# A change to a kernel

A Trainium2 kernel in raw Bass. Each change is traced through the code before it is run; then its result is given, and at the end why.

## The inputs

From the reference program:

~~~python
kernel_name = 'mk_gnn_preln_d1_gnn_r8_57709c'
_drawn_inputs = setup_inputs
def setup_inputs(seed: int=0):
    np.random.seed(seed)
    _w = jnp.asarray
    def _rec_inputs():
        import jax
        import jax.numpy as jnp
        _gk = jax.random.key(seed)
        x = -0.0003713 + 1 * jax.random.normal(jax.random.fold_in(_gk, 1), (12500, 128), jnp.float32)
        src = jax.random.randint(jax.random.fold_in(_gk, 2), (200000,), 0, 12500, jnp.int32)
        dst = jax.random.randint(jax.random.fold_in(_gk, 3), (200000,), 0, 12500, jnp.int32)
        _o = jnp.argsort(dst, stable=True)
        src = src[_o]
        dst = dst[_o]
        return (x, src, dst)
    x, src, dst = _rec_inputs()
    def _L0_gnn_setup():
        import jax, jax.numpy as jnp
        import numpy as np
        N, E, D, H = (12500, 75000, 128, 512)
        key = jax.random.key(seed)
        ks = jax.random.split(key, 9)
        s = 0.05
        return {'z': jax.random.normal(ks[0], (N, D), dtype=jnp.float32), 'edge_index': jax.random.randint(ks[1], (2, E), 0, N, dtype=jnp.int64), 'Wg': jax.random.normal(ks[2], (D, D), dtype=jnp.float32) * s, 'Ws': jax.random.normal(ks[3], (D, D), dtype=jnp.float32) * s, 'bg': jnp.zeros((D,), dtype=jnp.float32), 'W1': jax.random.normal(ks[4], (D, H), dtype=jnp.float32) * s, 'b1': jnp.zeros((H,), dtype=jnp.float32), 'W2': jax.random.normal(ks[5], (H, H), dtype=jnp.float32) * s, 'b2': jnp.zeros((H,), dtype=jnp.float32), 'W3': jax.random.normal(ks[6], (H, D), dtype=jnp.float32) * s, 'b3': jnp.zeros((D,), dtype=jnp.float32)}
    _L0_gnn_all = _L0_gnn_setup()
    _L0_gnn_in = {k: v for k, v in _L0_gnn_all.items() if k in ('Wg', 'Ws', 'bg', 'W1', 'b1', 'W2', 'b2', 'W3', 'b3')}
    del _L0_gnn_all
    return {'x': x, 'src': src, 'dst': dst, 'L0_gnn_Wg': _L0_gnn_in['Wg'], 'L0_gnn_Ws': _L0_gnn_in['Ws'], 'L0_gnn_bg': _L0_gnn_in['bg'], 'L0_gnn_W1': _L0_gnn_in['W1'], 'L0_gnn_b1': _L0_gnn_in['b1'], 'L0_gnn_W2': _L0_gnn_in['W2'], 'L0_gnn_b2': _L0_gnn_in['b2'], 'L0_gnn_W3': _L0_gnn_in['W3'], 'L0_gnn_b3': _L0_gnn_in['b3']}
def setup_inputs(seed=0):
    import zlib
    import numpy as np
    out = dict(_drawn_inputs(seed))
    spreads = {'L0_gnn_bg': (0.0, 0.1),
     'L0_gnn_b1': (0.0, 0.1),
     'L0_gnn_b2': (0.0, 0.1),
     'L0_gnn_b3': (0.0, 0.1)}
    factors = {}
    for name, (base, spread) in spreads.items():
        noise = np.random.default_rng([zlib.crc32(name.encode()), seed]).standard_normal(out[name].shape)
        drawn = base * np.exp(spread * noise) if base else spread * noise
        out[name] = jnp.asarray(drawn.astype(out[name].dtype))
    for name, factor in factors.items():
        out[name] = (out[name] * factor).astype(out[name].dtype)
    return out
~~~

## The kernel

This version passes the check below. Parts that the changes do not touch are left out, as marked.

~~~python
from contextlib import ExitStack
import numpy as np
import concourse.bass as bass
from concourse import mybir
ALU = mybir.AluOpType
ACT = mybir.ActivationFunctionType
AX = mybir.AxisListType
F32 = mybir.dt.float32
F16 = mybir.dt.float16
# ... lines 10 to 16 stand in the diff
RW = 258
EARLY_STEPS = 2
BLK = 256
SUB = 128
W = 19
REACH = 21
PB = 31
PERIOD_STEPS = (4, 2, 4) * 6
UT = 36
UCH = 4
CT = UT // UCH
PIECE = 6
WIDEST = 7
WSLOTS = 4
PAIRS_BETWEEN = (1, 1, 2, 1, 1, 2, 1, 2, 1, 1, 2, 1, 1, 2, 1, 2)
ARENA = 29638
SCALE = 1024.0
FAR = 32.0
EPS = 1e-5
def at(eng, sem, value):
    if not isinstance(value, int) or value > 0:
        eng.wait_ge(sem, value)
def wait_alone(eng, sem, value, passed):
    eng.wait_ge(sem, value)
    eng.sem_inc(passed)
def gnn_program(nc, x, src, dst, Wg, Ws, bg, W1, b1, W2, b2, W3, b3, out):
    N, D = x.shape
    E = src.shape[0]
    H = W1.shape[1]
    HC = H // P
    NT = BLK // P
    TILES = -(-E // P)
    BLOCKS = -(-N // BLK)
    SUBS = BLOCKS * NT
# ... lines 51 to 53 left out
    CHUNK = P * ROWS
    CHUNKS = N // CHUNK
    REST = N - CHUNKS * CHUNK
    RP, RR = REST // 2, 2
    TC = CHUNKS + 1
# ... lines 59 to 66 left out
    HI = 8 * CHUNKS + 1
# ... lines 68 to 70 left out
    NP = len(PIECES)
    UT0 = PB * BLK * E // (N * P) - 20
    UC = IC * P - UT0
    assert D == P and ROWS == 2 * GT and UNITS == len(PERIOD_STEPS) and STEPS == EARLY_STEPS + sum(PERIOD_STEPS) and REST <= 2 * P
# ... lines 75 to 90 left out
    PLACE = {m: k for k, m in enumerate(ORDER)}
    assert sorted(ORDER) == list(range(BLOCKS))
    with ExitStack() as ctx:
        def sb(name, shape, dt):
            return ctx.enter_context(nc.sbuf_tensor(name, shape, dt))
        def sem(name):
            return ctx.enter_context(nc.semaphore(name))
        table = nc.dram_tensor("h_table", (N, 2 * D), F16, kind="Internal").ap()
        codes_dram = nc.dram_tensor("unit_codes", (HI, P), F16, kind="Internal").ap()
        wg = sb("wg", [P, D], F32)
        ws = sb("ws", [P, D], F32)
        w1 = sb("w1", [P, H], F32)
        w2 = sb("w2", [P, HC, H], F32)
        w3 = sb("w3", [P, HC, D], F32)
        bgc = sb("bgc", [P, 1], F32)
        b1c = sb("b1c", [P, HC], F32)
        b2c = sb("b2c", [P, HC], F32)
        b3c = sb("b3c", [P, 1], F32)
        outT = sb("outT", [P, BLK], F32)
        ident = sb("ident", [P, P], F32)
        ident16 = sb("ident16", [P, P], F16)
        iota = sb("iota", [P, BLK], F32)
        ones32 = sb("ones32", [1, P], F32)
        ones16 = sb("ones16", [P, P], F16)
# ... lines 115 to 121 stand in the diff
        before16 = sb("before16", [P, P], F16)
        eps = sb("eps", [P, 1], F32)
        primed = sb("primed", [P, 1], F32)
        dense = sb("dense", [P, (2 * HC + 3) * BLK + NT * D], F32)
        ring = sb("ring", [P, RING * RW], F16)
        ring_tiles = ring[:].rearrange("p (t w) -> p t w", w=RW)
        STAGED = 2 * IC * P
        stage = ring[:, 0:2 * STAGED].bitcast(I32).rearrange("p (k c e) -> p k c e", k=2, c=IC)
        stage_rows = ring[:, 0:2 * STAGED].bitcast(I32).rearrange("p (k e) -> p k e", k=2)
        stagef = ring[:, RING * RW - 2 * STAGED:].bitcast(F32).rearrange("p (k c e) -> p k c e", k=2, c=IC)
        idx_all = sb("idx_all", [P, IC * P], I32)
        dst_all = sb("dst_all", [P, IC * P], F32)
        idx_by_chunk = idx_all[:].rearrange("p (q c) -> p c q", c=IC)
# ... lines 135 to 140 stand in the diff
        general_idx = sb("general_idx", [P, 1], I32)
        counts = sb("counts", [P, SUBS], F32)
        total = sb("total", [P, 1], F32)
        weight = sb("weight", [P, 2], F32)
        sub_share = sb("sub_share", [P, 2], F32)
        high_part = sb("high_part", [P, 2, D], F32)
        unit_weight = sb("unit_weight", [P, NT], F32)
        unit_share = sb("unit_share", [P, NT], F32)
        unit_high = high_part
        mean_rows = sb("mean_rows", [P, MEAN_BUFS + NT, D], F32)
        group_all = sb("group_all", [P, UC], F16)
        code_all = sb("code_all", [P, UC], F16)
        inside = sb("inside", [P, UT], F32)
        outside = sb("outside", [P, UT], F32)
        earlier_sum = outside
        group16 = sb("group16", [P, 2 * UT], F16)
        carry16 = sb("carry16", [P, HG], F16)
        q_sb = sb("q_sb", [P, P], F32)
        qd = sb("qd", [P, HI], F32)
        qlT = sb("qlT", [P, P], F16)
        general = sb("general", [1, 1], I32)
        xin = sb("xin", [P, CHUNKS * ROWS + RR, D], F32)
        tab = xin[:].bitcast(F16)
        arena = sb("arena", [P, ARENA], F16)
# ... lines 165 to 168 left out
        A_OHR = A_PAY + 2 * UT * HI
# ... lines 170 to 183 left out
        hval = arena[:, A_OHR:A_OHR + 4 * ROWS * (D + 2)].bitcast(F32).rearrange("p (s r d) -> p s r d", s=2, r=ROWS)
        SPLIT = 2 * UC
        split = [arena[:, k * SPLIT:(k + 1) * SPLIT].bitcast(I32) for k in range(8)]
        norm = arena[:, 0:4 * ROWS * 13].bitcast(F32)
        stats = norm[:, 0:12 * ROWS].rearrange("p (s r k) -> p s r k", s=2, k=6)
        pair_sums = norm[:, 12 * ROWS:16 * ROWS].rearrange("p (s r k) -> p s r k", s=2, k=2)
        apart, variance = (norm[:, k * ROWS:(k + 2) * ROWS].rearrange("p (s r) -> p s r", s=2) for k in (16, 18))
        sdev, scale, shift = (norm[:, k * ROWS:(k + 2) * ROWS].rearrange("p (s r) -> p s r", s=2) for k in (20, 22, 24))
        onehot = sb("onehot", [P, 2, W, P], F16)
        mask = onehot[:].rearrange("p b j w -> p (b j w)")[:, 0:TILES]
        tblk = sb("tblk", [P, 3, NT, 2 * D], F16)
        xblk = sb("xblk", [P, 3, NT, D], F32)
        SLOTS = 3
        h2T = dense[:, 0:HC * BLK].rearrange("p (c n) -> p c n", c=HC)
        h3T = dense[:, HC * BLK:2 * HC * BLK].rearrange("p (c n) -> p c n", c=HC)
        hownT, meanT, h1T = (dense[:, (2 * HC + k) * BLK:(2 * HC + k + 1) * BLK] for k in range(3))
        preT = dense[:, 2 * HC * BLK:(2 * HC + 2) * BLK]
        count = arena[:, 0:2 * BLK].bitcast(F32)
        share = arena[:, 2 * BLK:4 * BLK].bitcast(F32)
        oblk = dense[:, (2 * HC + 3) * BLK:].rearrange("p (t d) -> p t d", t=NT)
        banks = ctx.enter_context(nc.psum_tensor("banks", [P, 8, 512], F32))
# ... lines 205 to 225 left out
        begun_ps = banks[0:1, 6, 0:P]
# ... lines 227 to 231 left out
        dst_in = sem("dst_in")
        stage_padded = sem("stage_padded")
        stage_cast = sem("stage_cast")
        ident_zero = sem("ident_zero")
        ident_ready = sem("ident_ready")
        iota_ready = sem("iota_ready")
        consts_ready = sem("consts_ready")
        turned = sem("turned")
        idx_turned = sem("idx_turned")
        dst_turned = sem("dst_turned")
        first_spread = sem("first_spread")
        mask_ready = sem("mask_ready")
        begun_ready = sem("begun_ready")
        begun_turned = sem("begun_turned")
        reach_ready = sem("reach_ready")
        lead_ready = sem("lead_ready")
        total_ready = sem("total_ready")
        verdict_turned = sem("verdict_turned")
        general_ready = sem("general_ready")
        x_in = [sem(f"x_in{s}") for s in range(TC)]
        stats_done = sem("stats_done")
        spread_done = sem("spread_done")
        moments_done = sem("moments_done")
        sdev_ready = sem("sdev_ready")
# ... lines 256 to 262 stand in the diff
        issuing = sem("issuing")
        dve_passed = sem("dve_passed")
        gathered = [sem(f"gathered{s}") for s in range(RG)]
        rel_held = sem("rel_held")
        base_made = sem("base_made")
        split_done = sem("split_done")
        unit_placed = sem("unit_placed")
        hits_ready = sem("hits_ready")
        group_count_ready = sem("group_count_ready")
        carry_done = sem("carry_done")
        carry_taken = sem("carry_taken")
        oh_pay_ready = sem("oh_pay_ready")
        halves_counted = sem("halves_counted")
        earlier_ready = sem("earlier_ready")
        picked_ready = sem("picked_ready")
        rank_ready = sem("rank_ready")
        oh_rank_ready = sem("oh_rank_ready")
        q_done = sem("q_done")
        q_ready = sem("q_ready")
        qd_held = sem("qd_held")
        qT_done = sem("qT_done")
        qlT_ready = sem("qlT_ready")
        codes_out = sem("codes_out")
        codes_in = sem("codes_in")
        wide_ready = sem("wide_ready")
# ... lines 288 to 320 left out
        gen_idx_ready = sem("gen_idx_ready")
        gen_gathered = sem("gen_gathered")
        gen_counting = sem("gen_counting")
        pe_passed = sem("pe_passed")
        gen_onehot = sem("gen_onehot")
        gen_seg = sem("gen_seg")
        gen_moved = sem("gen_moved")
        x_chunk = x[0:CHUNKS * CHUNK, :].rearrange("(c p r) d -> c p r d", p=P, r=ROWS)
        t_chunk = table[0:CHUNKS * CHUNK, :].rearrange("(c p r) d -> c p r d", p=P, r=ROWS)
        x_rest = x[CHUNKS * CHUNK:N, :].rearrange("(p r) d -> p r d", r=RR)
        t_rest = table[CHUNKS * CHUNK:N, :].rearrange("(p r) d -> p r d", r=RR)
        def ring_column(slot):
            if isinstance(slot, int):
                return ring[:, slot * RW:slot * RW + 2 * D + 1]
            return ring[:, bass.ds(slot * RW, 2 * D + 1)]
        def window_slot(q, lead, j):
            if q == 0:
                return j
            first = window_first(q) % RING + j
            if first + REACH < RING:
                return lead + first
            if first >= RING:
                return lead + (first - RING)
            return (lead + first) & (RING - 1)
        def chunk_rows(c):
# ... lines 346 to 353 stand in the diff
        def over_blocks(eng, step):
            step(0, 0)
            with eng.Fori(1, BLOCKS - 1) as m:
                step(m, m)
            step(BLOCKS - 1, BLOCKS - 1)
        def again_over_blocks(eng, step):
            with eng.Fori(0, BLOCKS - 1) as m:
                step(m, m + BLOCKS)
            step(BLOCKS - 1, 2 * BLOCKS - 1)
        def over_all_tiles(eng, m, step):
            step(0, m * TILES + 1)
            with eng.Fori(1, TILES - 1) as t:
                step(t, m * TILES + t + 1)
            step(TILES - 1, (m + 1) * TILES)
        def is_general(eng):
            eng.wait_ge(general_ready, 1)
            return eng.value_load(general[0:1, 0:1], min_val=0, max_val=1) > 0
        def block_rows(m):
            if isinstance(m, int) and m == BLOCKS - 1:
                left = N - m * BLK
                return [(t, min(P, left - t * P)) for t in range(NT) if left > t * P]
            return None
        def width(m):
            return N - m * BLK if isinstance(m, int) and m == BLOCKS - 1 else BLK
# ... lines 378 to 385 left out
        def _(sp):
            for c in range(CHUNKS):
                sp.dma_start(xin[:, c * ROWS:(c + 1) * ROWS], x_chunk[c]).then_inc(x_in[c], 16)
            sp.dma_start(xin[0:RP, CHUNKS * ROWS:CHUNKS * ROWS + RR], x_rest).then_inc(x_in[CHUNKS], 16)
# ... lines 390 to 397 left out
            for c in range(TC):
                p, rows, _held = chunk_rows(c)
                sp.wait_ge(pair_ready, c + 1)
                sp.dma_start(t_chunk[c] if c < CHUNKS else t_rest, tab[0:p, c * ROWS:c * ROWS + rows]
# ... lines 402 to 405 left out
            def rows(dram, m, t, n):
# ... lines 407 to 409 left out
            def held(buf, t, n):
                return buf if n == BLK else buf[0:n, t]
            def load_table(m, slot, tsem):
                for t, n, inc in parts_of(m):
                    sp.dma_start(held(tblk[:, slot], t, n), rows(table, m, t, n)).then_inc(tsem, inc)
            def load_x(m, slot, xsem):
                for t, n, inc in parts_of(m):
                    sp.dma_start(held(xblk[:, slot], t, n), rows(x, m, t, n)).then_inc(xsem, inc)
            def store_block(m, k):
                sp.wait_ge(oblk_ready, k + 1)
                for t, n, inc in parts_of(m):
                    sp.dma_start(rows(out, m, t, n), held(oblk, t, n)).then_inc(out_in, inc)
# ... lines 422 to 451 left out
                    finish_block(PLACE[m])
                if n < UNITS - 1:
                    spread_codes(n + 1)
                finish_block(PLACE[blocks[-1]])
            finish_block(LAST_UNIT)
            finish_block(LAST_POOL)
            repeat = is_general(sp)
            sp.wait_ge(out_in, 16 * NT * BLOCKS)
            with sp.If(repeat):
                again_over_blocks(sp, again)
                sp.wait_ge(out_in, 2 * 16 * NT * BLOCKS)
        @block.gpsimd
        def _(pool):
            nc.gpsimd.memset(ident[:], 0.0).then_inc(ident_zero, 1)
            pool.wait_ge(ident_zero, 1)
            nc.gpsimd.affine_select(out=ident[:], in_=ident[:], compare_op=ALU.not_equal, fill=1.0, base=0,
                                    pattern=[[-1, P]], channel_multiplier=1).then_inc(ident_ready, 1)
            nc.gpsimd.iota(iota[:], pattern=[[1, BLK]], base=0, channel_multiplier=0,
                           allow_small_or_imprecise_dtypes=True).then_inc(iota_ready, 1)
            pool.wait_ge(ident_ready, 1)
            nc.gpsimd.tensor_copy(ident16[:], ident[:]).then_inc(ident_ready, 1)
            nc.gpsimd.iota(threshold[:], pattern=[[0, 1]], base=0, channel_multiplier=SUB,
                           allow_small_or_imprecise_dtypes=True).then_inc(iota_ready, 1)
            nc.gpsimd.iota(base_tab[:, 0:STEPS], pattern=[[SUB, STEPS]], base=0, channel_multiplier=0,
# ... lines 476 to 483 stand in the diff
            def gather_group(g):
                for j in range(GT):
                    nc.gpsimd.indirect_dma_start(
                        out=ring_tiles[:, g % RG * GT + j, 0:2 * D], out_offset=None, in_=table,
                        in_offset=bass.IndirectOffsetOnAxis(ap=idx_all[:, g * GT + j:g * GT + j + 1], axis=0),
                    ).then_inc(gathered[g % RG], 16)
            for pair in range(GROUPS // 2):
                if pair >= RG // 2:
                    wait_alone(pool, seg_done, pair - 2, issuing)
                gather_group(2 * pair)
                gather_group(2 * pair + 1)
            wait_alone(pool, seg_done, GROUPS // 2 - 2, issuing)
            gather_group(GROUPS - 1)
            with pool.If(is_general(pool)):
                def gather_tile(t, n):
                    wait_alone(pool, gen_idx_ready, n, issuing)
                    nc.gpsimd.indirect_dma_start(
                        out=ring_tiles[:, 0, 0:2 * D], out_offset=None, in_=table,
                        in_offset=bass.IndirectOffsetOnAxis(ap=general_idx[:, 0:1], axis=0),
                    ).then_inc(gen_gathered, 16)
                with pool.Fori(0, BLOCKS) as m:
                    pool.sem_inc(gen_counting)
                    over_all_tiles(pool, m, gather_tile)
                    wait_alone(pool, gen_seg, (m + 1) * TILES, issuing)
                    pool.inc_swdge_sem([gen_gathered], [16 * TILES], mode="sub")
        @block.tensor
        def _(pe):
# ... lines 511 to 526 left out
            nc.tensor.matmul(begun_ps, begun[:], ident[:], start=True, stop=True).then_inc(begun_turned, 1)
            def begin_sums(s):
                at(pe, mean_done, s)
                for g in range(2 * s + 1 if s else 0, 2 * s + 3):
                    pe.wait_ge(gathered[g % RG], 16 * GT * (g // RG + 1))
# ... lines 532 to 535 left out
            def sum_tiles(s, lead, tiles):
                for j in tiles:
                    mm = nc.tensor.matmul(main_ps[:, 0:2 * D + 1], onehot[:, s % 2, j, :],
# ... lines 539 to 545 left out
            def turn_own(slot):
                for t in range(NT):
                    for half in range(2):
                        mm = nc.tensor.matmul(own_ps[:, t * P:(t + 1) * P], tblk[:, slot, t, half * D:(half + 1) * D],
# ... lines 550 to 580 left out
            def gather_pairs(n, pairs):
                for pr in pairs:
# ... lines 583 to 585 left out
                    for g in range(2 * pr, min(2 * pr + 2, HI)):
# ... lines 587 to 593 left out
                        rows = P if g < HI - 1 else RP
                        to = unit_ps[pr % 2][:, g % 2 * 2 * D:(g % 2 + 1) * 2 * D]
                        for j in range(2):
                            mm = nc.tensor.matmul(to, wide_l[0:rows, piece % WSLOTS, k, j, :], tab[0:rows, 2 * g + j, :],
                                                  start=(j == 0), stop=(j == 1))
                    mm.then_inc(pair_done, 1)
            def sum_unit(n, pieces, last=False):
                for p in pieces:
# ... lines 602 to 607 left out
                    for g in range(lo, hi):
                        for h in range(NT):
                            mm = nc.tensor.matmul(unit_ps[h][:, 0:2 * D + 1],
                                                  wide[:, (NP + p) % WSLOTS, g - lo, h * P:(h + 1) * P],
                                                  unit_msgs[:, g, 0:2 * D + 1], start=(g == 0), stop=(g == HI - 1))
# ... lines 613 to 662 left out
            def general_sums(m):
                wait_alone(pe, gen_counting, m + 1, pe_passed)
                def sum_tile(t, n):
# ... lines 666 to 670 left out
                    for half in range(2):
                        nc.tensor.matmul(gen_sum_ps, ring_tiles[:, 0, half * D:(half + 1) * D], to_nodes,
# ... lines 673 to 743 left out
                    place_chunk(n + 1, 1)
                    lead = None
                    def beside_third(slot):
                        nonlocal lead
                        if slot == 3:
                            lead = begin_sums(steps[3])
                        if slot >= 4:
                            sum_tiles(steps[3], lead, some(W, 12, slot - 4))
                    layer3(third, kt, beside_third)
                else:
                    kt = k + 1
                    def beside_short(slot):
                        if slot == 9:
                            place_chunk(n + 1, 0)
                            place_chunk(n + 1, 1)
                    layer3(unit, kt, beside_short)
                layer4(kt)
                place_chunk(n + 1, 2)
                place_chunk(n + 1, 3)
                turn_out(kt)
                turn_codes(n + 1)
                sum_unit(n, range(NP - 2))
                turn(PLACE[PERIODS[n + 1][1][0]])
                sum_unit(n, range(NP - 2, NP))
            pe.wait_ge(dst_turned, TB)
# ... lines 769 to 774 stand in the diff
            turn_codes(0)
            for s in range(EARLY_STEPS):
                segment(s)
            turn(0)
            for n in range(UNITS):
                period(n)
            layer1(BLOCKS - 1, LAST_UNIT)
            turn_out(LAST_UNIT - 1)
            layer2(BLOCKS - 1, LAST_UNIT)
            last_layers(BLOCKS - 1, LAST_UNIT)
            segment(STEPS - 1)
            turn_out(LAST_UNIT)
            turn(LAST_POOL)
            layer1(PB - 1, LAST_POOL)
            pe.wait_ge(total_ready, 1)
            nc.tensor.matmul(verdict_ps, total[:], ones_col[:], start=True, stop=True).then_inc(verdict_turned, 1)
            layer2(PB - 1, LAST_POOL)
            last_layers(PB - 1, LAST_POOL)
            turn_out(LAST_POOL)
            with pe.If(is_general(pe)):
                with pe.Fori(0, BLOCKS - 1) as m:
                    general_sums(m)
                    dense_block(m, m + BLOCKS)
                general_sums(BLOCKS - 1)
                dense_block(BLOCKS - 1, 2 * BLOCKS - 1)
        @block.scalar
        def _(act):
            for k, (a, s) in enumerate(((src, src_in), (dst, dst_in))):
                act.wait_ge(stage_padded, k + 1)
                act.dma_start(stage_rows[0:FULLQ, k], a[0:E - ODD].rearrange("(q e) -> q e", e=STRIP)).then_inc(s, 16)
                act.dma_start(stage_rows[FULLQ:FULLQ + 1, k, 0:ODD], a[E - ODD:E].rearrange("(q e) -> q e", q=1)
                              ).then_inc(s, 16)
            def norm_sdev(c):
                s = c % 2
                p, rows, _held = chunk_rows(c)
                act.wait_ge(moments_done, c + 1)
                nc.scalar.activation(sdev[0:p, s, 0:rows], variance[0:p, s, 0:rows], ACT.Sqrt,
                                     bias=eps[0:p, 0:1], scale=1 / (D * SCALE ** 2)).then_inc(sdev_ready, 1)
            def norm_scale(c):
                s = c % 2
                p, rows, held = chunk_rows(c)
# ... lines 816 to 827 stand in the diff
                for k, s in enumerate((src_in, dst_in)):
                    act.wait_ge(s, 32)
                    nc.scalar.copy(stagef[:, k], stage[:, k]).then_inc(stage_cast, 1)
            def take_dst():
                for q in range(TB):
                    n = min(4, IC - 4 * q)
                    act.wait_ge(turned, TB + q + 1)
                    nc.scalar.copy(dst_by_chunk[:, 4 * q:4 * q + n],
                                   turn_ps[TB + q][:, 0:n * P].rearrange("p (c q) -> p c q", c=n)).then_inc(dst_turned, 1)
                act.wait_ge(dst_turned, TB)
            act.wait_ge(consts_ready, 1)
            nc.scalar.activation(primed[:], eps[:], ACT.Sqrt)
            norm_sdev(0)
            for c in range(TC):
                if 0 < c < TC - 1:
                    norm_sdev(c + 1)
                norm_scale(c)
                if c == 0:
                    norm_sdev(1)
                if c == 1:
                    cast_stage()
                if c == TC - 3:
                    take_dst()
            act.wait_ge(weights_in, 16 * 9)
            def take_rows(k):
# ... lines 853 to 882 left out
            def take_pairs(n, pairs):
                for pr in pairs:
# ... lines 885 to 888 left out
                    nc.scalar.copy(unit_msgs[:, 2 * pr:2 * pr + wide_of, 0:2 * D],
                                   unit_ps[pr % 2][:, 0:wide_of * 2 * D].rearrange("p (g d) -> p g d", d=2 * D)
# ... lines 891 to 969 left out
        def _(dve):
# ... lines 971 to 977 left out
            def norm_stats(c):
                s = c % 2
                p, rows, held = chunk_rows(c)
                dve.wait_ge(x_in[c], 16)
                for r in range(rows):
                    ins = nc.vector.bn_stats(stats[0:p, s, r], held[0:p, r])
                ins.then_inc(stats_done, 1)
                dve.wait_ge(stats_done, c + 1)
                halves = [stats[0:p, s, 0:rows, k:k + 2] for k in (1, 4)]
                nc.vector.tensor_tensor(pair_sums[0:p, s, 0:rows], halves[0], halves[1], ALU.add)
                nc.vector.tensor_tensor(apart[0:p, s, 0:rows], halves[0][:, :, 0], halves[1][:, :, 0], ALU.subtract
                                        ).then_inc(spread_done, 1)
                dve.wait_ge(spread_done, 2 * c + 1)
                nc.vector.scalar_tensor_tensor(out=variance[0:p, s, 0:rows], in0=apart[0:p, s, 0:rows], scalar=D / 4.0,
                                               in1=apart[0:p, s, 0:rows], op0=ALU.mult, op1=ALU.mult).then_inc(spread_done, 1)
                dve.wait_ge(spread_done, 2 * c + 2)
                nc.vector.tensor_tensor(variance[0:p, s, 0:rows], variance[0:p, s, 0:rows], pair_sums[0:p, s, 0:rows, 1], ALU.add
                                        ).then_inc(moments_done, 1)
            def norm_shift(c):
                s = c % 2
                p, rows, held = chunk_rows(c)
                dve.wait_ge(sdev_ready, c + 1)
                nc.vector.reciprocal(scale[0:p, s, 0:rows], sdev[0:p, s, 0:rows]).then_inc(scale_done, 1)
                dve.wait_ge(scale_done, c + 1)
                nc.vector.scalar_tensor_tensor(out=shift[0:p, s, 0:rows], in0=pair_sums[0:p, s, 0:rows, 0],
# ... lines 1003 to 1020 stand in the diff
                    dve.wait_ge(turned, q + 1)
                    nc.vector.tensor_copy(idx_by_chunk[:, 4 * q:4 * q + n],
                                          turn_ps[q][:, 0:n * P].rearrange("p (c q) -> p c q", c=n)).then_inc(idx_turned, 1)
                dve.wait_ge(idx_turned, TB)
            def count_ring():
                dve.wait_ge(turned, 2 * TB)
                nc.vector.memset(ring_tiles[:, :, 2 * D:2 * D + 1], 1.0)
            def make_bases():
                dve.wait_ge(iota_ready, 5)
                nc.vector.tensor_copy(iota16[:], iota[:, 0:P])
                nc.vector.tensor_scalar(node16[:], iota[:], 1.0, None, ALU.add)
                nc.vector.tensor_scalar(code_ptr[:, 0:1], threshold[:], 1.0 / SUB, 1.0, ALU.mult, ALU.add
                                        ).then_inc(base_made, 1)
                dve.wait_ge(base_made, 1)
                nc.vector.tensor_scalar(code_ptr[:, 1:2], code_ptr[:, 0:1], float(P), None, ALU.add)
                nc.vector.memset(group16[:, 0:UT], -1.0)
                nc.vector.memset(carry16[:], 0.0)
                nc.vector.tensor_scalar(before16[:], node16[:, 0:P], code_ptr[:, 0:1], None, ALU.is_gt
                                        ).then_inc(base_made, 1)
                dve.wait_ge(base_made, 2)
            def take_windows():
                dve.wait_ge(first_spread, 1)
                dve.wait_ge(iota_ready, 5)
                nc.vector.tensor_scalar(mask, first_ps, threshold[:, 0:1], None, ALU.is_lt).then_inc(mask_ready, 1)
                dve.wait_ge(mask_ready, 1)
# ... lines 1046 to 1052 stand in the diff
                dve.wait_ge(reach_ready, 2)
                nc.vector.tensor_scalar(unit_row[:], unit_reach[:], float(UC - UT), None, ALU.min
                                        ).then_inc(lead_ready, 1)
                nc.vector.tensor_scalar(lead_row[:], reach_row, 0.0, float(REACH), ALU.max, ALU.min
                                        ).then_inc(lead_ready, 1)
# ... lines 1058 to 1063 stand in the diff
                nc.vector.tensor_scalar(row, sources, 15, 1, ALU.bitwise_and, ALU.logical_shift_right)
                nc.vector.tensor_scalar(late, sources, CHUNKS * CHUNK, 0, ALU.subtract, ALU.max)
                nc.vector.tensor_scalar(odd, sources, 1, 7, ALU.bitwise_and, ALU.logical_shift_left)
                nc.vector.tensor_scalar(part, sources, 4, P - 1, ALU.logical_shift_right, ALU.bitwise_and
                                        ).then_inc(split_done, 1)
                dve.wait_ge(split_done, 1)
                nc.vector.tensor_scalar(half, late, 1, None, ALU.logical_shift_right)
                nc.vector.tensor_scalar(tenth, late, 4, None, ALU.logical_shift_right)
                nc.vector.tensor_tensor(high, high, row, ALU.add)
                nc.vector.tensor_tensor(code, odd, part, ALU.add).then_inc(split_done, 1)
                dve.wait_ge(split_done, 2)
                nc.vector.tensor_scalar(group_all[:], high, HI - 1, None, ALU.min)
                nc.vector.tensor_tensor(row, half, tenth, ALU.subtract).then_inc(split_done, 1)
                dve.wait_ge(split_done, 3)
                nc.vector.scalar_tensor_tensor(out=code_all[:], in0=code, scalar=1.0, in1=row, op0=ALU.add, op1=ALU.add
                                               ).then_inc(split_done, 1)
                dve.wait_ge(split_done, 4)
            def spread_onehot(s, dsts):
                b = s % 2
                held = rel_ps[:, b]
                at(dve, onehot_ready, s - 1)
                nc.vector.tensor_scalar(held, dsts, base_tab[:, s:s + 1], None, ALU.subtract).then_inc(rel_held, 1)
                dve.wait_ge(rel_held, s + 1)
                nc.vector.tensor_tensor(onehot[:, b], iota16[:].unsqueeze(1).to_broadcast([P, W, P]),
                                        held.unsqueeze(2).to_broadcast([P, W, P]), ALU.is_equal
# ... lines 1089 to 1098 left out
            def finish(s):
                b = s % 2
                high, low, number = main_ps[:, 0:D], main_ps[:, D:2 * D], main_ps[:, 2 * D:2 * D + 1]
# ... lines 1102 to 1108 left out
                nc.vector.tensor_scalar(high_part[:, b], high, sub_share[:, b:b + 1], None, ALU.mult
# ... lines 1110 to 1113 left out
                nc.vector.scalar_tensor_tensor(out=mean_rows[:, s % MEAN_BUFS], in0=low, scalar=sub_share[:, b:b + 1],
                                               in1=high_part[:, b], op0=ALU.mult, op1=ALU.add).then_inc(mean_done, 1)
            def place_edges(n):
# ... lines 1117 to 1120 left out
                nc.vector.tensor_scalar(place_ps[:, 2], dst_all[:, bass.ds(lead + UT0, UT)],
                                        base_tab[:, (n + PB) * NT:(n + PB) * NT + 1], -FAR, ALU.subtract, ALU.max
# ... lines 1123 to 1127 left out
                nc.vector.scalar_tensor_tensor(out=outside[:], in0=place_ps[:, 2], scalar=float(BLK) + FAR, in1=inside[:],
                                               op0=ALU.min, op1=ALU.subtract).then_inc(unit_placed, 1)
                dve.wait_ge(unit_placed, 4 * n + 3)
                nc.vector.scalar_tensor_tensor(out=group_of, in0=outside[:], scalar=512.0,
                                               in1=group_all[:, bass.ds(lead, UT)], op0=ALU.mult, op1=ALU.add
# ... lines 1133 to 1139 left out
            def count_groups(n):
                half, quarter = UT // 2, UT // 4
                at(dve, carry_done, n)
                nc.vector.tensor_tensor(group_count, hits[:, 0:half], hits[:, half:UT], ALU.add).then_inc(halves_counted, 1)
                dve.wait_ge(halves_counted, n + 1)
                nc.vector.tensor_tensor(group_count[:, 0:quarter], group_count[:, 0:quarter], group_count[:, quarter:half], ALU.add
                                        ).then_inc(group_count_ready, 1)
            def count_earlier(n):
# ... lines 1148 to 1152 left out
                nc.vector.tensor_tensor(earlier[:, 0:half], earlier[:, 0:half], earlier[:, half:UT], ALU.add
                                        ).then_inc(earlier_ready, 1)
                dve.wait_ge(earlier_ready, 4 * n + 2)
                nc.vector.tensor_tensor(earlier[:, 0:quarter], earlier[:, 0:quarter], earlier[:, quarter:half], ALU.add
                                        ).then_inc(earlier_ready, 1)
                dve.wait_ge(earlier_ready, 4 * n + 3)
                nc.vector.tensor_reduce(earlier_sum[:], earlier[:, 0:quarter].rearrange("p d t -> p t d"), AX.X, ALU.add
                                        ).then_inc(earlier_ready, 1)
            def load_edges(n):
                at(dve, wide_ready, 2 * NP * (n - 1) + NP)
                for k in range(2):
                    ins = nc.vector.tensor_tensor(oh_pay[:, :, k], hits[:, :, 0:HI],
                                                  place_ps[:, 1 + k].unsqueeze(2).to_broadcast([P, UT, HI]), ALU.mult)
                ins.then_inc(oh_pay_ready, 1)
                dve.wait_ge(oh_pay_ready, n + 1)
            def rank_edges(n):
                dve.wait_ge(carry_taken, n + 1)
                nc.vector.tensor_tensor(hits, hits, carry16[:].unsqueeze(1).to_broadcast([P, UT, HG]), ALU.mult
                                        ).then_inc(picked_ready, 1)
                dve.wait_ge(picked_ready, 2 * n + 1)
                nc.vector.tensor_tensor(hits[:, :, 0:HG // 2], hits[:, :, 0:HG // 2], hits[:, :, HG // 2:HG], ALU.add
                                        ).then_inc(picked_ready, 1)
                dve.wait_ge(picked_ready, 2 * n + 2)
                nc.vector.tensor_reduce(rank_ps, hits[:, :, 0:HG // 2], AX.X, ALU.add).then_inc(rank_ready, 1)
                dve.wait_ge(rank_ready, 2 * n + 1)
                dve.wait_ge(earlier_ready, 4 * n + 4)
                nc.vector.tensor_tensor(rank_ps, rank_ps, earlier_sum[:], ALU.add).then_inc(rank_ready, 1)
# ... lines 1180 to 1193 left out
            def match_codes(n, pieces):
                for p in pieces:
# ... lines 1196 to 1199 left out
                    for j in range(2):
                        ins = nc.vector.tensor_scalar(wide_l[:, p % WSLOTS, 0:hi - lo, j, :],
                                                      codes[:, lo * P:hi * P].rearrange("p (g w) -> p g w", w=P),
                                                      code_ptr[:, j:j + 1], None, ALU.is_equal)
                    ins.then_inc(wide_ready, 1)
            def match_nodes(n, pieces):
                for p in pieces:
                    lo, hi = PIECES[p]
                    take_wide(n, NP + p)
                    for g in range(lo, hi):
                        ins = nc.vector.tensor_scalar(wide[:, (NP + p) % WSLOTS, g - lo], node16[:], qd[:, g:g + 1], None,
                                                      ALU.is_equal)
                    ins.then_inc(wide_ready, 1)
# ... lines 1213 to 1217 left out
            def finish_unit(n):
                dve.wait_ge(sum_done, NP * (n + 1))
                for h in range(NT):
                    high, low, number = (unit_ps[h][:, 0:D], unit_ps[h][:, D:2 * D], unit_ps[h][:, 2 * D:2 * D + 1])
# ... lines 1222 to 1227 left out
                    nc.vector.tensor_scalar(unit_high[:, h], high, unit_share[:, h:h + 1], None, ALU.mult
# ... lines 1229 to 1232 left out
                    nc.vector.scalar_tensor_tensor(out=mean_rows[:, MEAN_BUFS + h], in0=low, scalar=unit_share[:, h:h + 1],
                                                   in1=unit_high[:, h], op0=ALU.mult, op1=ALU.add
                                                   ).then_inc(unit_mean_done, 1)
            def mean(m, k, total, number):
                w = width(m)
                nc.vector.tensor_scalar(count[:, 0:w], number[:, 0:w], 1.0, SCALE, ALU.max, ALU.mult
# ... lines 1239 to 1242 left out
                nc.vector.tensor_tensor(meanT[:, 0:w], total[:, 0:w], share[:, 0:w], ALU.mult
# ... lines 1244 to 1248 left out
            def add_residual(k, slot):
                dve.wait_ge(l4_done, k + 1)
                at(dve, out_in, 16 * NT * k)
                nc.vector.tensor_tensor(oblk[:], out_ps, xblk[:, slot], ALU.add).then_inc(oblk_ready, 1)
# ... lines 1253 to 1284 left out
                spread_ranks(n + 1, range(2))
                residual(k)
                step(steps[1])
                match_nodes(n, [0, 1])
                if len(steps) == 4:
                    match_nodes(n, [2, 3])
                    if n:
                        residual(k + 1)
                    step(steps[2])
                    spread_ranks(n + 1, range(2, UCH))
                    step(steps[3])
                    residual(PLACE[blocks[-1]])
                else:
                    spread_ranks(n + 1, range(2, UCH))
                    residual(PLACE[blocks[-1]])
                    match_nodes(n, [2, 3])
                match_nodes(n, [4, 5, 6, 7])
                take_nodes(n + 1)
                match_codes(n + 1, range(WSLOTS - 1))
                finish_unit(n)
                match_codes(n + 1, [WSLOTS - 1])
            norm_stats(0)
            norm_shift(0)
            for c in range(TC):
                if c < TC - 1:
# ... lines 1310 to 1319 stand in the diff
            split_sources()
            take_leads()
            nc.vector.memset(unit_msgs[:, :, 2 * D:2 * D + 1], 1.0).then_inc(base_made, 1)
            nc.vector.tensor_copy(iota_ps, iota[:, 0:HG]).then_inc(base_made, 1)
            dve.wait_ge(base_made, 4)
            place_edges(0)
            count_groups(0)
            count_earlier(0)
            make_onehot(0)
            load_edges(0)
            rank_edges(0)
            spread_ranks(0, range(UCH))
            make_onehot(1)
            take_nodes(0)
            match_codes(0, range(WSLOTS))
            for s in range(EARLY_STEPS):
                step(s)
            for n in range(UNITS):
                period(n)
            step(STEPS - 1)
            dve.wait_ge(unit_mean_done, NT * UNITS)
            dve.wait_ge(mean_done, STEPS)
            nc.vector.tensor_reduce(total[:], counts[:], AX.X, ALU.add).then_inc(total_ready, 1)
            residual(LAST_UNIT)
            dve.wait_ge(verdict_turned, 1)
            nc.vector.tensor_scalar(general[:], verdict_ps, float(E), None, ALU.not_equal).then_inc(general_ready, 1)
            residual(LAST_POOL)
            with dve.If(is_general(dve)):
                def spread_tile(t, n):
                    nc.vector.tensor_copy(general_idx[:, 0:1], idx_all[:, bass.ds(t, 1)]).then_inc(gen_idx_ready, 1)
                    nc.vector.tensor_scalar(onehot[:, 0, 0:NT, :].rearrange("p t w -> p (t w)"), iota[:],
# ... lines 1351 to 1353 left out
                def general_block(m, k):
# ... lines 1355 to 1357 left out
                    nc.vector.tensor_scalar(dst_all[:], dst_all[:], float(BLK), None, ALU.subtract
# ... lines 1359 to 1378 left out
~~~

## The check

Each version is built for the chip and then run in the instruction-level simulator with its race detector on. The run must end, and the outputs must be finite and agree with the reference within bounds. A version can fail by a data race, a semaphore race, a deadlock, NaN or inf, wrong values, a read of memory that it has not written, or a refusal by the build. The simulator fills memory that was never written with NaN and refuses most reads of bytes that still belong to an earlier tile.

## Change 1, to the kernel above

~~~diff
--- before.py
+++ after.py
@@ -10,7 +10,6 @@
 I32 = mybir.dt.int32
 P = 128
 ROWS = 16
-DVE_ROWS = 2
 GT = 8
 RG = 8
 RING = RG * GT
@@ -115,7 +114,6 @@
         ones_col = sb("ones_col", [P, 1], F32)
         threshold = sb("threshold", [P, 1], F32)
         base_tab = sb("base_tab", [P, SUBS], F32)
-        first_row = sb("first_row", [1, SUBS], F32)
         iota16 = sb("iota16", [P, P], F16)
         node16 = sb("node16", [P, BLK], F16)
         code_ptr = sb("code_ptr", [P, 2], F32)
@@ -135,6 +133,7 @@
         dst_by_chunk = dst_all[:].rearrange("p (q c) -> p c q", c=IC)
         begun = sb("begun", [P, 1], F32)
         reach_row = dense[0:1, 2 * GT * P:2 * GT * P + SUBS]
+        first_row = dense[0:1, 2 * GT * P + SUBS:2 * GT * P + 2 * SUBS]
         lead_row = sb("lead_row", [1, SUBS], I32)
         unit_reach = sb("unit_reach", [1, UNITS], F32)
         unit_row = sb("unit_row", [1, UNITS], I32)
@@ -256,7 +255,6 @@
         scale_done = sem("scale_done")
         shift_ready = sem("shift_ready")
         scaled = sem("scaled")
-        dve_scaled = sem("dve_scaled")
         high_ready = sem("high_ready")
         pair_ready = sem("pair_ready")
         table_in = [sem(f"table_in{s}") for s in range(2)]
@@ -346,8 +344,6 @@
             if c < CHUNKS:
                 return P, ROWS, xin[:, c * ROWS:(c + 1) * ROWS]
             return RP, RR, xin[:, CHUNKS * ROWS:CHUNKS * ROWS + RR]
-        def dve_rows(c):
-            return max(1, DVE_ROWS * chunk_rows(c)[1] // ROWS)
         def table_whole(eng):
             for s in range(2):
                 eng.wait_ge(table_in[s], 16 * ((TC + 1 - s) // 2))
@@ -476,8 +472,16 @@
                            allow_small_or_imprecise_dtypes=True).then_inc(iota_ready, 1)
             nc.gpsimd.iota(base_tab[:, STEPS:SUBS], pattern=[[SUB, SUBS - STEPS]], base=STEPS * SUB - 1, channel_multiplier=0,
                            allow_small_or_imprecise_dtypes=True).then_inc(iota_ready, 1)
-            nc.gpsimd.iota(first_row[:], pattern=[[16, SUBS]], base=-15, channel_multiplier=0,
+            nc.gpsimd.iota(first_row, pattern=[[16, SUBS]], base=-15, channel_multiplier=0,
                            allow_small_or_imprecise_dtypes=True).then_inc(iota_ready, 1)
+            def norm_low(c):
+                s = c % 2
+                p, rows, _held = chunk_rows(c)
+                pool.wait_ge(high_ready, c + 1)
+                nc.gpsimd.tensor_tensor(tab[0:p, c * ROWS:c * ROWS + rows, D:2 * D], hval[0:p, s, 0:rows, 0:D],
+                                        tab[0:p, c * ROWS:c * ROWS + rows, 0:D], ALU.subtract).then_inc(pair_ready, 1)
+            for c in range(TC):
+                norm_low(c)
             table_whole(pool)
             pool.wait_ge(turned, 2 * TB)
             pool.wait_ge(idx_turned, TB)
@@ -769,6 +773,7 @@
             pe.wait_ge(ident_ready, 2)
             pe.wait_ge(weights_in, 16 * 9)
             pe.wait_ge(lead_ready, 2)
+            pe.wait_ge(pair_ready, TC)
             carry_groups(0)
             for c in range(UCH):
                 place_chunk(0, c)
@@ -816,12 +821,11 @@
                 to = hval[:, s]
                 at(act, pair_ready, c - 1)
                 act.wait_ge(shift_ready, c + 1)
-                for r in range(dve_rows(c), rows):
+                for r in range(rows):
                     ins = nc.scalar.activation(to[0:p, r, 0:D], held[0:p, r], ACT.Relu,
                                                bias=shift[0:p, s, r:r + 1], scale=scale[0:p, s, r:r + 1])
                 ins.then_inc(scaled, 1)
                 act.wait_ge(scaled, c + 1)
-                act.wait_ge(dve_scaled, c + 1)
                 nc.scalar.activation(tab[0:p, c * ROWS:c * ROWS + rows, 0:D], hval[0:p, s, 0:rows, 0:D], ACT.Relu
                                      ).then_inc(high_ready, 1)
             def cast_stage():
@@ -1003,18 +1007,6 @@
                                                scalar=-0.5, in1=scale[0:p, s, 0:rows],
                                                op0=ALU.mult, op1=ALU.mult).then_inc(shift_ready, 1)
                 dve.wait_ge(shift_ready, c + 1)
-                for r in range(dve_rows(c)):
-                    ins = nc.vector.tensor_scalar(hval[0:p, s, r, 0:D], held[0:p, r], scale[0:p, s, r:r + 1],
-                                                  shift[0:p, s, r:r + 1], ALU.mult, ALU.add)
-                ins.then_inc(dve_scaled, 1)
-            def norm_low(c):
-                s = c % 2
-                p, rows, _held = chunk_rows(c)
-                dve.wait_ge(high_ready, c + 1)
-                nc.vector.scalar_tensor_tensor(out=tab[0:p, c * ROWS:c * ROWS + rows, D:2 * D],
-                                               in0=hval[0:p, s, 0:rows, 0:D],
-                                               scalar=0.0, in1=tab[0:p, c * ROWS:c * ROWS + rows, 0:D],
-                                               op0=ALU.max, op1=ALU.subtract).then_inc(pair_ready, 1)
             def take_idx():
                 for q in range(TB):
                     n = min(4, IC - 4 * q)
@@ -1046,7 +1038,7 @@
                 nc.vector.tensor_reduce(begun[:], mask, AX.X, ALU.add).then_inc(begun_ready, 1)
             def take_leads():
                 dve.wait_ge(begun_turned, 1)
-                nc.vector.tensor_tensor(reach_row, begun_ps[:, 0:SUBS], first_row[:], ALU.subtract
+                nc.vector.tensor_tensor(reach_row, begun_ps[:, 0:SUBS], first_row, ALU.subtract
                                         ).then_inc(reach_ready, 1)
                 nc.vector.tensor_scalar(unit_reach[:], begun_ps[:, STEPS:SUBS:NT], float(1 + UT0), 0.0,
                                         ALU.subtract, ALU.max).then_inc(reach_ready, 1)
@@ -1058,6 +1050,8 @@
                 dve.wait_ge(lead_ready, 2)
                 read_unit_lead(0)
             def split_sources():
+                dve.wait_ge(scaled, TC)
+                dve.wait_ge(pair_ready, TC)
                 sources = idx_all[:, UT0:UT0 + UC]
                 high, row, late, half, tenth, odd, part, code = split
                 nc.vector.tensor_scalar(high, sources, 11, 3, ALU.logical_shift_right, ALU.logical_shift_left)
@@ -1310,10 +1304,8 @@
                     norm_stats(c + 1)
                 if c:
                     norm_shift(c)
-                    norm_low(c - 1)
                 if c == TC - 3:
                     take_idx()
-            norm_low(TC - 1)
             make_bases()
             take_windows()
             count_ring()
~~~

### Trace

1. The hunks, in order.
 - `DVE_ROWS`, `dve_rows` and semaphore `dve_scaled` go.
 - `first_row` moves from its own tensor to `dense[0:1, 2*GT*P+SUBS : 2*GT*P+2*SUBS]`.
 - Pool: iota writes the moved `first_row`; `norm_low` now runs on Pool, waiting `high_ready`, reading `hval` and `tab`, incrementing `pair_ready`.
 - PE: `pair_ready >= TC` before `carry_groups(0)`.
 - ACT: Relu over all rows; the `dve_scaled` wait goes.
 - DVE: its scaling rows and its `norm_low` go, with the `high_ready` waits.
 - `take_leads` uses `first_row` without `[:]`.
 - `split_sources` waits `scaled` and `pair_ready` at TC.
 - The two `norm_low` calls in the DVE loop go.

2. Constants. N=12500 and BLK=256 give BLOCKS=49 and SUBS=98. CHUNK=128*16=2048, CHUNKS=6, REST=212, RP=106, RR=2, TC=7.

3. Does the moved `first_row` collide? `reach_row` is dense[0:1, 2048:2146] and `first_row` is 2146:2244, so they are disjoint. dense has (8+3)*256+2*128=3072 columns, so the slice is inside. It shares bytes with `hownT` (2048:2304) and `preT` (2048:2560). The own turn starts with PE's `turn(0)`, after `pe.wait_ge(lead_ready, 2)`. DVE increments `lead_ready` after `dve.wait_ge(reach_ready, 2)`, so the `first_row` read is over by then. No printed line writes those bytes earlier. Iota increments: iota 1, threshold 2, `base_tab` 3 and 4, `first_row` 5; `take_windows` waits 5 before `take_leads` reads. The operand is an fp32 AP on partition 0 beside a PSUM operand; one PSUM input is allowed on VectorE. Closed.

4. Is the new Pool instruction legal and equal in value? Its operands are `hval` fp32, `tab` fp16 in and fp16 out, all SBUF; the Trainium skill bars GpSimd from PSUM. The old form clamped `hval` at 0 because the two DVE rows held the unclamped affine result. Now `for r in range(rows)` with `ACT.Relu` covers all 16 rows (2 in the last chunk), so `hval` is already non-negative and `hval - high` is the same low half. Partitions are 0:p and rows match on all operands, 106 and 2 at c=6.

5. Is `hval` reused too early? `hval` has two slots. At c=2 ACT does `at(act, pair_ready, 1)`, which is Pool's `norm_low(0)`; at c=6 it waits 5, which is `norm_low(4)`. Pool's increments come in chunk order, since its loop issues the `norm_low` calls in chunk order on one engine, and each is at completion. ACT's own earlier read of the slot is covered as well: Pool waited `high_ready` for it. Closed by `pair_ready`.

6. Does writing `tab` destroy `x` still being read? `tab` aliases `xin`. The readers of chunk c are DVE `bn_stats` and ACT's scaling. ACT waits `shift_ready, c+1`, which follows `stats_done` on DVE, then `scaled, c+1`, before writing the high half. Pool writes the low half after `high_ready`. The DVE readers that needed `dve_scaled` are gone. Closed.

7. The removed DVE `high_ready` waits may have protected `scale` and `shift`, which have two slots. `norm_shift(c)` overwrites the slot that ACT's `norm_scale(c-2)` reads. Formerly `norm_low(c-2)` on DVE came first. Does anything remain? ACT's order is sdev0, scale0, sdev1, sdev2, scale1, sdev3, scale2, ..., sdev6, scale5, scale6.
 - c=2: DVE waits `sdev_ready, 3`. sdev2 issues after scale0, in which ACT executed `act.wait_ge(scaled, 1)`, and that increment sits on the last scaling activation. ScalarE's queue is strict FIFO in the Trainium skill's account of PSUM and its engines, so the earlier rows are read too.
 - c=4: sdev4 follows scale2, `scaled` 3.
 - c=6: sdev6, issued in iteration 5, follows scale4, `scaled` 5.
 The chain runs through an ACT wait, not queue order alone. Closed by `act.wait_ge(scaled, c + 1)` with `dve.wait_ge(sdev_ready, c + 1)`.

8. Variance and sdev slots: `norm_stats(c+1)` overwrites the variance that sdev(c-1) read, and `norm_shift(c-1)` earlier in DVE's stream waited that `sdev_ready`. sdev(c) overwrites the sdev that `reciprocal` for c-2 read; DVE waited `scale_done` and `shift_ready` for c-2 before the `moments_done` of c. `pair_sums` of c-2 is read last by `shift`, also waited. All closed without the removed block.

9. Arena reuse. `split_sources` overwrites `norm`, and later DVE work overwrites `hval`. `scaled >= 7` ends the reads of scale and shift; `pair_ready >= 7` ends Pool's and, through `high_ready`, ACT's reads of `hval`. Between the loop and that wait stand `make_bases`, `take_windows` and `count_ring`: they write `iota16`, `node16`, `code_ptr`, `group16`, `carry16`, `before16`, `mask` (inside `onehot`), `begun` and the ring's count column. None is in the arena. `count_ring` waits `turned, 2*TB`, which ends the use of the staged ring. Closed.

10. Did the old `high_ready` wait also order `dst_all` for DVE? ACT's `take_dst` runs at c=4 and ends with `act.wait_ge(dst_turned, TB)`. `scaled` 7 follows it, and DVE waits that before `place_edges(0)`. Closed by the added wait.

11. PE's reads of `tab` in `gather_pairs` no longer get their order through DVE's last `norm_low`; `pe.wait_ge(pair_ready, TC)` gives it directly, and DVE's added wait ahead of `lead_ready` gives it too. SP's stores wait `pair_ready, c+1` as before.

12. Could it hang? Pool's `norm_low` needs ACT, and ACT needs DVE moments, PE's `turned` at c=4 and Pool's `norm_low(c-2)`. PE's turns precede its new wait. Their full waits are left out, but Pool supplies ident and iotas before `norm_low`. `table_whole(pool)` comes after all seven low halves, so SP's stores can finish first. DVE's `take_idx` at c=4 needs stage casts made by ACT at c=1. No cycle appears.

13. Semaphores: `pair_ready` has one incrementing engine, reaching 7; `scaled` has only ACT, reaching 7; `high_ready` reaches 7. Waits are monotone, with no mixing. `first_row` leaves a separate allocation, so space shrinks.

14. Weighing. The riskiest new access is `norm_shift(c)` overwriting `scale`/`shift` after DVE lost its `high_ready` wait; ACT's `scaled` wait ahead of sdev(c) closes it. The second is `first_row` in `dense`, closed by `lead_ready`, with left-out early uses of `dense` as the remaining uncertainty. The forecast is a pass.

Verdict before the run: it passes the check (chance of passing: 88 in 100).

### Result

The version passed the check.

## Why change 1 passed

A near version failed with a data race:

~~~text
RaceCondition: Single-core race (core 0)
WRITE(arena) without proper synchronization with prior op READ(arena) which is Activation instruction #104, but this WRITE is only synchronized with Activation instructions through #103.
Prior Instruction I-23585 : ACT Activation wait:S[shift_ready]>=6 out=[dt.float32@arena_set+12163:[[14819, 128], [1, 128]]] in=[dt.float32@xin_set+10240:[[12544, 128], [1, 128]], dt.float32@arena_set+400:[[14819, 128], [1, 1]], dt.float32@arena_set+368:[[14819, 128], [1, 1]], 0] func=ActivationFunctionType.Relu 
[cut]
~~~

From that version to this one:

~~~diff
--- before.py
+++ after.py
@@ -774,4 +774,5 @@
             pe.wait_ge(weights_in, 16 * 9)
             pe.wait_ge(lead_ready, 2)
+            pe.wait_ge(pair_ready, TC)
             carry_groups(0)
             for c in range(UCH):
@@ -1050,4 +1051,6 @@
                 read_unit_lead(0)
             def split_sources():
+                dve.wait_ge(scaled, TC)
+                dve.wait_ge(pair_ready, TC)
                 sources = idx_all[:, UT0:UT0 + UC]
                 high, row, late, half, tenth, odd, part, code = split
~~~

The change takes `norm_low` off DVE, and with it DVE's wait `dve.wait_ge(high_ready, c + 1)`. The place most exposed is `split_sources`, whose `split` views start at column 0 of `arena`, where `norm` also lies. DVE's last remaining wait on ACT before it is `sdev_ready` for chunk 6, and ACT issues `norm_sdev(6)` before `norm_scale(5)`. So nothing else makes DVE wait until chunks 5 and 6 are scaled. The added `dve.wait_ge(scaled, TC)` does, and `dve.wait_ge(pair_ready, TC)` also ends the `hval` reads.

The near version lacks these lines. Its message names an ACT Relu with `wait:S[shift_ready]>=6`, input `xin_set+10240` (5*2048, so chunk 5, row 0), and reads of `arena_set+400` and `+368`, which are `shift` and `scale` of slot 1 (384+16 and 352+16). The write, synchronised only through #103, is not named. It is likely the first writes of `split_sources`, with #103 likely `norm_sdev(6)`. The rule, that an overwrite must wait for the other engine's read, comes from the message.

The PE wait on `pair_ready` orders the `tab` reads in `gather_pairs` directly; DVE's wait on `pair_ready` ahead of `lead_ready`, which PE waits for, orders them too. What omitting it alone would do is not run.

On a chip. No chip run of this version is shown, and a pass in the simulator leaves that open.

The trace in hindsight. The forecast was right. Step 9 decided it: it names `split_sources` overwriting `norm` and closes it with "`scaled >= 7` ends the reads of scale and shift", the reads that the near version's message shows. Step 1 is wrong in one detail on which nothing rests: of the two removed `norm_low` calls only `norm_low(c - 1)` stood in the DVE loop, while `norm_low(TC - 1)` stood after it. Step 14 ranked `norm_shift(c)` as the riskiest access, while the run puts the exposure at the arena reuse of step 9; step 7's closing holds on recount (`scaled` 1, 3 and 5 before sdev2, sdev4 and sdev6). Step 11's view of the PE wait fits the code, but no run isolates it. Steps 3 and 12 rested partly on left-out lines: early uses of `dense`, and the full waits of PE's turns. The pass settles both doubts for the checker.

To carry over. When work moves off an engine, list the waits that leave with it, and check that each later reuse of the aliased buffer on that engine still waits for the other engines' last reads, not only for an earlier instruction of theirs.
